# A change to a kernel

A Trainium2 kernel in raw Bass. Each change is traced through the code before it is run; then its result is given, and at the end why.

## The inputs

The reference program's inputs, by name, type and shape:

~~~text
x: float32 [4, 512, 256]
cond_2048: float32 [4, 512]
mask_BxSx1_fk1: float32 [4, 512, 1]
mask_BxS_ff1: float32 [4, 512]
L0_cond_ln_w: float32 [256]
L0_cond_ln_b: float32 [256]
L0_cond_Wq: float32 [256, 256]
L0_cond_bq: float32 [256]
L0_cond_Wk: float32 [256, 256]
L0_cond_bk: float32 [256]
L0_cond_Wv: float32 [256, 256]
L0_cond_bv: float32 [256]
L0_cond_W_emb: float32 [512, 512]
L0_cond_b_emb: float32 [512]
L0_cond_ln2_w: float32 [256]
L0_cond_ln2_b: float32 [256]
L0_cond_W_out: float32 [256, 256]
L0_cond_b_out: float32 [256]
L1_cond_norm_w: float32 [256]
L1_cond_norm_b: float32 [256]
L1_cond_q_w: float32 [256, 256]
L1_cond_q_b: float32 [256]
L1_cond_k_w: float32 [256, 256]
L1_cond_k_b: float32 [256]
L1_cond_v_w: float32 [256, 256]
L1_cond_v_b: float32 [256]
L1_cond_emb_w: float32 [512, 512]
L1_cond_emb_b: float32 [512]
L1_cond_sb_norm_w: float32 [256]
L1_cond_sb_norm_b: float32 [256]
L1_cond_out_w: float32 [256, 256]
L1_cond_out_b: float32 [256]
~~~

## The kernel

This version passes the check below. Parts that the changes do not touch are left out, as marked.

~~~python
from contextlib import ExitStack
import numpy as np
import concourse.bass as bass
from concourse import mybir
P = 128
B, T, D, TE = 4, 512, 256, 512
NT = T // P
KT = D // P
H0, DH0 = 8, 32
H1, DH1 = 16, 16
G, HG = 4, 4
EPS = 1e-5
MASKED = 1.0e6
N_COLS = 46
SPLIT = 6 * DH1
R_MASK = SPLIT
R_MAX = R_MASK + 3
K_MAX = R_MAX
K_EXP = R_MAX + 2
PROBS = 2
PLACES_Q = (slice(0, 3), slice(3, 5), slice(5, 6))
PLACES_K = (slice(1, 6, 2), slice(2, 5, 2), slice(0, 1))
F32 = mybir.dt.float32
BF16 = mybir.dt.bfloat16
ALU = mybir.AluOpType
ACT = mybir.ActivationFunctionType
AX = mybir.AxisListType
class Signal:
    def __init__(self, sem, per_batch):
        self.sem, self.per_batch = sem, per_batch
    def at(self, b, k):
        return b * self.per_batch + k
class Chain:
    def __init__(self, engine, steps, b):
        self.engine, self.steps, self.b, self.k = engine, steps, b, 0
    def __call__(self, instruction):
        self.k += 1
        instruction.then_inc(self.steps.sem, 1)
        self.engine.wait_ge(self.steps.sem, self.steps.at(self.b, self.k))
def build(nc, a, out):
    with ExitStack() as ctx:
        def sb(name, shape, dt=F32):
            return ctx.enter_context(nc.sbuf_tensor(name, shape, dt))
        def sem(name):
            return ctx.enter_context(nc.semaphore(name))
        def counted(name, per_batch):
            return Signal(sem(name), per_batch)
        consts = sb("consts", [P, 2 * P])
        ident = consts[:, 0:P]
        block_diag = consts[:, P:2 * P]
        ident_bf = sb("ident_bf", [P, P], BF16)
        w_qv0 = sb("w_qv0", [P, KT, 2 * D])
        w_k0 = sb("w_k0", [P, KT, D])
        w_out = [sb(f"w_out{i}", [P, KT, D]) for i in range(2)]
        w_q1 = sb("w_q1", [P, KT, D])
        w_k1 = sb("w_k1", [P, KT, D])
        w_v1 = sb("w_v1", [P, KT, D])
        probs = sb("probs", [P, PROBS, HG, T])
        cols = sb("cols", [P, N_COLS])
        pair = lambda k: cols[:, k:k + 2 * KT].rearrange("p (i f) -> p i f", f=KT)
        ln_w, ln_b, ln2_w, ln2_b = (pair(2 * KT * k) for k in range(4))
        b_emb = cols[:, 16:24].rearrange("p (i o) -> p i o", o=4)
        bias_col_in = cols[:, 24:30].rearrange("p (i f) -> p i f", f=KT)
        cond = cols[:, 30:46].rearrange("p (c b) -> p c b", b=B)
        ln_b_wide = sb("ln_b_wide", [P, 2, KT, P])
        bias_col = sb("bias_col", [P, 3, KT])
        vec = sb("vec", [P, 5 * D])
        bias_qv0_in = vec[:, 0:2 * D]
        bias_v1_in = vec[:, 2 * D:3 * D]
        bias_out = vec[:, 3 * D:5 * D].rearrange("p (i d) -> p i d", i=2)
        bias_qv0 = sb("bias_qv0", [P, 2 * D])
        bias_v1 = sb("bias_v1", [P, D])
        cond_tanh = sb("cond_tanh", [P, TE // P, B])
        cond_t = sb("cond_t", [P, TE // P, B])
        emb = sb("emb", [P, 2, 4, B])
        emb_s1 = sb("emb_s1", [P, 2, KT, B])
        emb_t = sb("emb_t", [P, 2, KT, B])
        by_batch = sb("by_batch", [P, 16, B])
        film = by_batch[:, 0:8, :].rearrange("p (i c f) b -> p i c f b", i=2, c=2)
        minus_half = sb("minus_half", [P, NT])
        eps_col = sb("eps_col", [P, NT])
        x = sb("x", [P, B, NT, D])
        xn = [sb("xn_in", [P, NT, D]), sb("xn_mid", [P, NT, D])]
        xn_t = sb("xn_t", [P, KT, T])
        stats = [sb(f"stats{i}", [P, NT, 6]) for i in range(2)]
        mean_var = [sb(f"mean_var{i}", [P, NT, 2]) for i in range(2)]
# ... lines 87 to 89 left out
        film_now = sb("film_now", [P, 2 * KT])
        mask_now = sb("mask_now", [P, NT])
        half_h = sb("half_h", [P, KT, T])
        tanh_h = sb("tanh_h", [P, KT, T])
        y = sb("y", [P, NT, D])
        mask1_part = sb("mask1_part", [B, 3, T], BF16)
        qk = sb("qk", [P, KT, 2, T])
        qk_rest = sb("qk_rest", [P, KT, 2, T])
        qk_part = sb("qk_part", [P, 3, KT, 2, T], BF16)
        w_emb = [v.rearrange("p (c n) -> p c n", c=TE // P) for v in (
            qk[:, :, :, :].rearrange("p f s t -> p (f s t)"),
            qk_part[:, 0:2, :, :, :].rearrange("p a f s t -> p (a f s t)").bitcast(F32))]
        mask1_wide = qk_rest[0:B, :, :, :].rearrange("p f s t -> p (f s) t")
        mask1_rows, mask1_rest = mask1_wide[:, 0, :], mask1_wide[:, 1:4, :]
        q_stack = sb("q_stack", [P, H1, T], BF16)
        k_stack = sb("k_stack", [P, H1, T], BF16)
        v_sum = sb("v_sum", [P, NT, D])
        v1 = sb("v1", [P, NT, H1, 32])
        row_max = sb("row_max", [P, G, NT, HG])
        max_rest = sb("max_rest", [P, G, NT, HG])
        max_part = sb("max_part", [P, G, NT, 2, HG], BF16)
        max_row = sb("max_row", [2 * HG, G, T], BF16)
        o_sb = sb("o_sb", [P, 2, T])
        o_rec = sb("o_rec", [P, G, NT, HG])
        probs_room = probs[:, :, :, :].rearrange("p a b t -> p (a b t)")
# ... lines 115 to 128 left out
        ps = ctx.enter_context(nc.psum_tensor("ps", [P, 8, 512], F32))
        scratch = nc.dram_tensor("scratch", (KT, 2, SPLIT, P // DH1, T), BF16, kind="Internal").ap()
        mask1_scratch = nc.dram_tensor("mask1_scratch", (B, 3, T), BF16, kind="Internal").ap()
        SCORES = 0
        MAXIMA = 3
        OUTPUT = 5
        TURNED = 6
        SIDE = 7
        loads = ("cols", "ident", "x_first", "w_k0_qv0", "vectors", "masks", "w_qkv1", "w_emb", "w_out", "x_rest")
        loaded = {name: sem(f"loaded_{name}") for name in loads}
        s_tanh_c, s_cond_t, s_wide, s_ident_bf = sem("s_tanh_c"), sem("s_cond_t"), sem("s_wide"), sem("s_ident_bf")
        s_bias0_ps, s_weights0, s_bias1_ps, s_setup = sem("s_bias0_ps"), sem("s_weights0"), sem("s_bias1_ps"), sem("s_setup")
        s_setup_pool, s_setup_dve = sem("s_setup_pool"), sem("s_setup_dve")
        s_v1_clear, s_bias1_read = sem("s_v1_clear"), sem("s_bias1_read")
        s_mask_parts, s_mask_kept = sem("s_mask_parts"), sem("s_mask_kept")
        stats_ready = [counted(f"stats_ready{i}", 1) for i in range(4)]
        rstd_ready = [counted(f"rstd_ready{i}", 1) for i in range(4)]
        xn_ready = [counted(f"xn_ready{i}", NT) for i in range(4)]
        tp_ready = [counted(f"tp_ready{i}", KT) for i in range(4)]
        xnt_ready = [counted(f"xnt_ready{i}", KT) for i in range(2)]
        half_ready = [counted(f"half_ready{i}", KT) for i in range(2)]
        tanh_ready = [counted(f"tanh_ready{i}", 1) for i in range(2)]
        silu_ready = [counted(f"silu_ready{i}", KT) for i in range(2)]
        out_ps = [counted(f"out_ps{i}", 2) for i in range(2)]
        plus_ready = [counted(f"plus_ready{i}", 1) for i in range(2)]
        x_ready = [counted(f"x_ready{i}", 2) for i in range(2)]
        mask0_loaded = counted("mask0_loaded", 16)
# ... lines 156 to 201 left out
        dve_post = counted("dve_post", 2)
        mask_now_ready = counted("mask_now_ready", 1)
        pool_norm = [counted(f"pool_norm{i}", 1) for i in range(4)]
        SETUP_POOL = 4
        STEPS = G * NT
        XN_PRE, QK_AT, XN_POST, OUT_AT, V_AT = (1, 2), ((3, 4), (7, 8)), (5, 6), (9, 10), (11, 12)
        SECOND_PART = (6, 10)
        block = ctx.enter_context(nc.Block())
        rows = lambda v: v.rearrange("(c p) n -> p c n", p=P)
        tokens_of = lambda b: x[:, bass.ds(b, 1), :, :].rearrange("p a n d -> p (a n) d")
        def first(b):
            return isinstance(b, int) and b == 0
        TURN_AT, ATT_AT, Y_AT, APPLY_AT, XN_AT, SILU_AT, LAST_AT = 0, 1, 2, 3, 4, 5, 6
        def layer0(engine, stage_a, both):
            stage_a(0)
            with engine.Fori(0, B - 1) as b:
                both(b)
        def maxima_at(pre, att_b, s):
            g, m = divmod(s + 2 + NT, HG)
            if g < G:
                return (att_b, g, m)
            return (pre, g - G, m)
        def rows_turned_at(pre, att_b, s):
            if s % NT != 2:
                return (None, 0)
            return (att_b, s // NT + 1) if s // NT + 1 < G else (pre, 0)
        def layer1(engine, turn, last_b):
            turn(0, None, None, last_b)
            turn(1, 0, None)
            with engine.Fori(1, B - 1) as b:
                turn(b + 1, b, b - 1)
            turn(None, B - 1, B - 2)
            turn(None, None, B - 1)
        @block.sync
        def _(sp):
            def load(name, dst, src):
                sp.dma_start(dst, src).then_inc(loaded[name], 16)
            def load_mask(b):
                sp.dma_start(mask0_wide[:, :], a["mask_BxSx1_fk1"][b].rearrange("t a -> a t").to_broadcast([P, T])
                             ).then_inc(mask0_loaded.sem, 16)
            load("cols", cols[:, :], a["cols"])
# ... lines 243 to 245 left out
            load("w_k0_qv0", w_qv0[:, :, D:2 * D], rows(a["L0_cond_Wv"]))
            load("ident", consts[:, :], a["consts"])
            load("vectors", vec[:, :], a["vectors"].rearrange("(a n) -> a n", a=1).to_broadcast([P, 5 * D]))
            load_mask(0)
# ... lines 250 to 265 left out
            def keep(b, f, part):
                ready = (part0_ready, part1_ready, part2_ready)[part]
                for side, places in enumerate((PLACES_Q[part], PLACES_K[part])):
                    to = scratch[f, side].rearrange("(j l) h t -> (l h) j t", j=6)[:, places, :]
                    n = len(range(*places.indices(6)))
                    if side == 0:
                        sp.wait_ge(ready.sem, ready.at(b, f + 1))
                    sp.dma_start(to, qk_part[:, part, f, side, :].unsqueeze(1).to_broadcast([P, n, T])
                                 ).then_inc(part_kept[f].sem, 16)
            def load_stack(b, g):
                f, h = divmod(g * HG, P // DH1)
                sp.wait_ge(part_kept[f].sem, part_kept[f].at(b, 6 * 16))
                for side, stack in enumerate((q_stack, k_stack)):
                    sp.dma_start(stack[0:SPLIT, g * HG:(g + 1) * HG, :], scratch[f, side, :, h:h + HG, :]
                                 ).then_inc(stack_loaded[g].sem, 16)
                sp.dma_start(k_stack[R_MASK:R_MASK + 3, g * HG:(g + 1) * HG, :],
                             mask1_scratch[bass.ds(b, 1)].rearrange("a r t -> r a t").to_broadcast([3, HG, T])
                             ).then_inc(stack_loaded[g].sem, 16)
            def load_max(b, g):
                sp.wait_ge(max_row_ready.sem, max_row_ready.at(b, g + 1))
                for part in range(2):
                    r = R_MAX + part
                    sp.dma_start(q_stack[r:r + 1, g * HG:(g + 1) * HG, :],
                                 max_row[part * HG:(part + 1) * HG, g, :]).then_inc(max_loaded[g].sem, 16)
# ... lines 290 to 328 left out
        def _(pool):
            k0 = [0]
            def link(instruction):
                k0[0] += 1
                instruction.then_inc(s_setup_pool, 1)
                pool.wait_ge(s_setup_pool, k0[0])
            link(nc.gpsimd.memset(minus_half[:, :], -0.5))
            link(nc.gpsimd.memset(eps_col[:, :], EPS))
            def clear():
                link(nc.gpsimd.memset(q_stack[SPLIT:P, :, :], 1.0))
                link(nc.gpsimd.memset(k_stack[SPLIT:P, :, :], 1.0))
                assert k0[0] == SETUP_POOL
                pool.wait_ge(loaded["masks"], 2 * 16)
                link(nc.gpsimd.tensor_scalar(mask1_rest[:, 0, :], mask1_rows, 1.0, MASKED, ALU.subtract, ALU.mult))
                link(nc.gpsimd.tensor_copy(mask1_part[:, 0, :], mask1_rest[:, 0, :]))
# ... lines 344 to 347 left out
            def norm(i, b):
                m = i % 2
                pool.wait_ge(stats_ready[i].sem, stats_ready[i].at(b, 1))
                nc.gpsimd.tensor_tensor(var_eps[m][:, :], mean_var[m][:, :, 1], eps_col[:, :], ALU.add).then_inc(pool_norm[i].sem, 1)
                pool.wait_ge(pool_norm[i].sem, pool_norm[i].at(b, 1))
                nc.gpsimd.tensor_tensor(rstd[m][:, :], var_eps[m][:, :], minus_half[:, :], ALU.pow).then_inc(rstd_ready[i].sem, 1)
            def plus_bias(layer, b):
                pool.wait_ge(xn_ready[2 * layer].sem, xn_ready[2 * layer].at(b, NT))
                nc.gpsimd.tensor_tensor(spare[:, 4:5], eps_col[:, 0:1], eps_col[:, 0:1], ALU.add)
                nc.gpsimd.tensor_tensor(tokens_of(b), tokens_of(b), bias_out[:, layer:layer + 1, :].to_broadcast([P, NT, D]),
                                        ALU.add).then_inc(plus_ready[layer].sem, 1)
            def stage_a(b):
                norm(0, b)
                pool.wait_ge(loaded["vectors"], 16)
                plus_bias(0, b)
                pool.wait_ge(plus_ready[0].sem, plus_ready[0].at(b, 1))
                clear()
                pool.wait_ge(loaded["x_rest"], 16)
            def both(b):
                norm(0, b + 1)
                plus_bias(0, b + 1)
                norm(1, b)
            layer0(pool, stage_a, both)
            def split(b, f):
                pool.wait_ge(part0_ready.sem, part0_ready.at(b, f + 1))
                nc.gpsimd.tensor_tensor(qk_rest[:, f, :, :], qk[:, f, :, :], qk_part[:, 0, f, :, :], ALU.subtract
                                        ).then_inc(rest_ready.sem, 1)
                pool.wait_ge(part1_ready.sem, part1_ready.at(b, f + 1))
                nc.gpsimd.tensor_tensor(qk_part[:, 2, f, :, :], qk_rest[:, f, :, :], qk_part[:, 1, f, :, :], ALU.subtract
                                        ).then_inc(part2_ready.sem, 1)
            def last_b(s):
                if s == Y_AT:
                    norm(1, B - 1)
# ... lines 381 to 394 left out
        def _(act):
            act.wait_ge(loaded["cols"], 16)
            nc.scalar.activation(cond_tanh[:, :, :], cond, ACT.Tanh, scale=0.5).then_inc(s_tanh_c, 1)
            def take_xn_t(layer, b, f, bank):
                act.wait_ge(tp_ready[2 * layer].sem, tp_ready[2 * layer].at(b, f + 1))
                nc.scalar.copy(xn_t[:, f, :], ps[:, bank, :]).then_inc(xnt_ready[layer].sem, 1)
            def modulate(layer, b, f, bank):
                act.wait_ge(tp_ready[2 * layer + 1].sem, tp_ready[2 * layer + 1].at(b, f + 1))
                nc.scalar.activation(half_h[:, f, :], ps[:, bank, :], ACT.Identity, bias=film_now[:, KT + f:KT + f + 1],
                                     scale=film_now[:, f:f + 1]).then_inc(half_ready[layer].sem, 1)
            def tanh(layer, b):
                act.wait_ge(half_ready[layer].sem, half_ready[layer].at(b, KT))
                nc.scalar.activation(tanh_h[:, :, :], half_h[:, :, :], ACT.Tanh).then_inc(tanh_ready[layer].sem, 1)
            def a_exp_k(b):
                for f in range(KT):
                    act.wait_ge(k_max_ready.sem, k_max_ready.at(b, f + 1))
                    nc.scalar.activation(k_exp[:, f, :], k_exp[:, f, :], ACT.Exp, bias=k_negmax[:, f:f + 1],
                                         accum_out=k_sum[:, f:f + 1]).then_inc(k_exp_ready.sem, 1)
            def a_exp_q(b):
                act.wait_ge(q_cent_ready.sem, q_cent_ready.at(b, 1))
                nc.scalar.activation(q_exp, qv[:, :, 0:D], ACT.Exp).then_inc(q_exp_ready.sem, 1)
            def b_take(b, bank):
                act.wait_ge(k_tok_ps.sem, k_tok_ps.at(b, 1))
                nc.scalar.copy(k_tok[:, :, :], ps[:, bank:bank + 2, :]).then_inc(k_tok_ready.sem, 1)
                act.wait_ge(q_t_ps.sem, q_t_ps.at(b, 1))
                nc.scalar.copy(q_t[:, :, :], ps[:, bank + 2:bank + 4, :]).then_inc(q_t_ready.sem, 1)
            def take_xn(b):
                for f in range(KT):
                    take_xn_t(0, b, f, f)
            def modulated(b, bank):
                for f in range(KT):
                    modulate(0, b, f, bank + f)
                tanh(0, b)
            def stage_a(b):
                take_xn(b)
                a_exp_k(b)
                a_exp_q(b)
            def both(b):
                b_take(b, 4)
                take_xn(b + 1)
                a_exp_k(b + 1)
                modulated(b, 4)
                a_exp_q(b + 1)
            layer0(act, stage_a, both)
            def last_b(s):
                if s == TURN_AT:
                    b_take(B - 1, 0)
                if s == XN_AT:
                    modulated(B - 1, 0)
            def take_qk(b, f, side):
                act.wait_ge(qk_ps.sem, qk_ps.at(b, 2 * f + side + 1))
                nc.scalar.activation(qk[:, f, side, :], ps[:, SIDE, :], ACT.Identity, bias=bias_col[:, 1 + side, f:f + 1]
                                     ).then_inc(qk_ready.sem, 1)
            def first_part(b, f):
                if not first(b):
                    act.wait_ge(part_kept[f].sem, part_kept[f].at(b - 1, 3 * 16))
                act.wait_ge(qk_ready.sem, qk_ready.at(b, 2 * f + 2))
                nc.scalar.copy(qk_part[:, 0, f, :, :], qk[:, f, :, :]).then_inc(part0_ready.sem, 1)
            def second_part(b, f):
                act.wait_ge(rest_ready.sem, rest_ready.at(b, f + 1))
                nc.scalar.copy(qk_part[:, 1, f, :, :], qk_rest[:, f, :, :]).then_inc(part1_ready.sem, 1)
            def exponential(b, s, hh):
                u = HG * s + hh
                act.wait_ge(s_ps.sem, s_ps.at(b, u + 1))
                if s >= PROBS:
                    act.wait_ge(probs_used.sem, probs_used.at(b, s - PROBS + 1))
                elif not first(b):
                    act.wait_ge(probs_used.sem, probs_used.at(b - 1, STEPS + s - PROBS + 1))
                nc.scalar.activation(probs[:, s % PROBS, hh, :], ps[:, SCORES + u % 3, :], ACT.Exp
                                     ).then_inc(probs_ready.sem, 1)
            def take_o(b, g):
                act.wait_ge(probs_used.sem, probs_used.at(b, NT * (g + 1)))
                if g >= 2:
                    act.wait_ge(o_tp_ps.sem, o_tp_ps.at(b, g - 1))
                elif not first(b):
                    act.wait_ge(o_tp_ps.sem, o_tp_ps.at(b - 1, G + g - 1))
                nc.scalar.copy(o_sb[:, g % 2, :], ps[:, OUTPUT, :]).then_inc(o_copied.sem, 1)
            def read_side(pre, post, s):
                if post is not None and s in XN_POST:
# ... lines 474 to 486 left out
            def turn(pre, att_b, post, beside=lambda s: None):
                for s in range(STEPS):
                    beside(s)
                    for hh in range(HG):
                        if att_b is not None:
                            exponential(att_b, s, hh)
                        if hh == 0:
                            read_side(pre, post, s - 1)
                        if hh == 2 and att_b is not None and s in (4, 8, 12):
                            take_o(att_b, s // NT - 1)
                        if hh == 2 and post is not None and s == 0:
                            take_o(post, G - 1)
            layer1(act, turn, last_b)
        @block.vector
        def _(dve):
            k0 = [0]
            def link(instruction):
                k0[0] += 1
                instruction.then_inc(s_setup_dve, 1)
                dve.wait_ge(s_setup_dve, k0[0])
            def weights0():
                dve.wait_ge(loaded["cols"], 16)
                nc.vector.tensor_copy(ln_b_wide[:, :, :, :], ln_b[:, :, :].unsqueeze(3).to_broadcast([P, 2, KT, P])
                                      ).then_inc(s_wide, 1)
                dve.wait_ge(s_tanh_c, 1)
                link(nc.vector.scalar_tensor_tensor(cond_t[:, :, :], cond_tanh[:, :, :], 1.0, cond, ALU.add, ALU.mult))
                nc.vector.tensor_scalar(cond_t[:, :, :], cond_t[:, :, :], 0.5, None, ALU.mult).then_inc(s_cond_t, 1)
            def gains(layer, weights):
                for f in range(KT):
                    for wt in weights:
                        last = nc.vector.tensor_scalar(wt[:, f, :], wt[:, f, :], ln_w[:, layer, f:f + 1], None, ALU.mult)
                return last
            def biases0():
                dve.wait_ge(s_bias0_ps, 1)
                gains(0, (w_k0, w_qv0)).then_inc(s_weights0, 1)
                nc.vector.tensor_tensor(bias_col[:, 0, :], ps[:, 4, 0:KT], bias_col_in[:, 0, :], ALU.add)
                dve.wait_ge(loaded["vectors"], 16)
                link(nc.vector.tensor_tensor(bias_qv0[:, :], ps[:, 5, :], bias_qv0_in, ALU.add))
            def rest_of_setup():
                dve.wait_ge(loaded["ident"], 16)
                nc.vector.tensor_copy(ident_bf[:, :], ident).then_inc(s_ident_bf, 1)
                dve.wait_ge(s_bias1_ps, 1)
                nc.vector.tensor_tensor(bias_col[:, 1:3, :], ps[:, 4, 0:2 * KT].rearrange("p (i f) -> p i f", f=KT),
                                        bias_col_in[:, 1:3, :], ALU.add)
                nc.vector.tensor_tensor(bias_v1[:, :], ps[:, 5, 0:D], bias_v1_in, ALU.add
                                        ).then_inc(s_bias1_read, 1)
                link(gains(1, (w_q1, w_k1, w_v1)))
                link(nc.vector.tensor_tensor(emb[:, :, :, :], ps[:, 6, 0:2 * 4 * B].rearrange("p (i o b) -> p i o b", i=2, o=4),
                                             b_emb[:, :, :].unsqueeze(3).to_broadcast([P, 2, 4, B]), ALU.add))
                link(nc.vector.tensor_scalar(emb_s1[:, :, :, :], emb[:, :, 0:KT, :], 1.0, 0.5, ALU.add, ALU.mult))
                nc.vector.tensor_tensor(film[:, :, 0, :, :], emb_s1[:, :, :, :],
                                        ln2_w[:, :, :].unsqueeze(3).to_broadcast([P, 2, KT, B]), ALU.mult)
                link(nc.vector.tensor_tensor(emb_t[:, :, :, :], emb_s1[:, :, :, :],
                                             ln2_b[:, :, :].unsqueeze(3).to_broadcast([P, 2, KT, B]), ALU.mult))
                for i in range(2):
                    last = nc.vector.scalar_tensor_tensor(film[:, i, 1, :, :], emb[:, i, KT:2 * KT, :], 0.5,
                                                          emb_t[:, i, :, :], ALU.mult, ALU.add)
                last.then_inc(s_setup, 1)
                dve.wait_ge(s_setup, 1)
            def token_stats(i, src, n):
                return nc.vector.bn_stats(stats[i % 2][:, n, :], src[:, n, :])
            def mean_and_variance(i, b):
                m = i % 2
                nc.vector.tensor_copy(spare[:, i:i + 1], stats[m][:, 0, 0:1])
                for n in range(NT):
                    last = nc.vector.bn_aggr(mean_var[m][:, n, :], stats[m][:, n, :])
                last.then_inc(stats_ready[i].sem, 1)
            def norm_stats(i, b, src, step):
                for n in range(NT):
                    last = token_stats(i, src, n)
                step(last)
                mean_and_variance(i, b)
            def norm_tile(i, b, src, n):
                m = i % 2
                if n == 0:
                    dve.wait_ge(stats_ready[i].sem, stats_ready[i].at(b, 1))
                    dve.wait_ge(rstd_ready[i].sem, rstd_ready[i].at(b, 1))
                nc.vector.tensor_scalar(xn[m][:, n, :], src[:, n, :], mean_var[m][:, n, 0:1], rstd[m][:, n:n + 1],
                                        ALU.subtract, ALU.mult).then_inc(xn_ready[i].sem, 1)
            def norm_apply(i, b, src):
                for n in range(NT):
                    norm_tile(i, b, src, n)
            def silu(layer, b, f):
                if f == 0:
                    dve.wait_ge(tanh_ready[layer].sem, tanh_ready[layer].at(b, 1))
                nc.vector.scalar_tensor_tensor(tanh_h[:, f, :], tanh_h[:, f, :], 1.0, half_h[:, f, :],
                                               ALU.add, ALU.mult).then_inc(silu_ready[layer].sem, 1)
            def residual(layer, b, j, bank):
                if j == 0:
                    dve.wait_ge(plus_ready[layer].sem, plus_ready[layer].at(b, 1))
                dve.wait_ge(out_ps[layer].sem, out_ps[layer].at(b, j + 1))
                tiles = x[:, bass.ds(b, 1), 2 * j:2 * j + 2, :].rearrange("p a n d -> p (a n) d")
                nc.vector.tensor_tensor(tiles, ps[:, bank, :].rearrange("p (n d) -> p n d", d=D), tiles,
                                        ALU.add).then_inc(x_ready[layer].sem, 1)
            def this_batch(dst, first, count, b):
                return nc.vector.tensor_copy(dst, by_batch[:, first:first + count, bass.ds(b, 1)].rearrange("p a b -> p (a b)"))
            class A:
                def __init__(self, b):
                    self.b, self.step = b, Chain(dve, dve_a, b)
                def stats(self):
                    norm_stats(0, self.b, tokens_of(self.b), self.step)
                def apply(self):
                    norm_apply(0, self.b, tokens_of(self.b))
                    dve.wait_ge(mask0_loaded.sem, mask0_loaded.at(self.b, 16))
                    self.step(nc.vector.tensor_scalar(mask0_wide[:, :], mask0_wide[:, :], 1.0, MASKED, ALU.subtract, ALU.mult))
                def keys(self, f):
                    dve.wait_ge(k0_ps.sem, k0_ps.at(self.b, f + 1))
                    self.step(nc.vector.scalar_tensor_tensor(k_exp[:, f, :], ps[:, 2 + f, :], bias_col[:, 0, f:f + 1],
                                                             mask0_wide[:, :], ALU.add, ALU.add))
                    nc.vector.tensor_reduce(k_negmax[:, f:f + 1], k_exp[:, f, :], AX.X, ALU.max, negate=True
                                            ).then_inc(k_max_ready.sem, 1)
                    if f == KT - 1:
                        self.step(this_batch(mask_now[:, :], 8, NT, self.b))
                def take_qv(self, n):
                    dve.wait_ge(qv_ps.sem, qv_ps.at(self.b, n + 1))
                    nc.vector.tensor_tensor(qv[:, n, :], ps[:, n, :], bias_qv0[:, :], ALU.add).then_inc(qv_read.sem, 1)
                def centre(self):
                    dve.wait_ge(qv_read.sem, qv_read.at(self.b, NT))
                    q_in = qv[:, :, 0:D].rearrange("p n (h l) -> p n h l", l=DH0)
                    self.step(nc.vector.tensor_reduce(q_max[:, :, :], q_in, AX.X, ALU.max))
                    for n in range(NT):
                        last = nc.vector.tensor_tensor(q_in[:, n], q_in[:, n],
                                                       q_max[:, n, :].unsqueeze(2).to_broadcast([P, H0, DH0]), ALU.subtract)
                    last.then_inc(q_cent_ready.sem, 1)
                    for n in range(NT):
                        last = nc.vector.tensor_scalar(qv[:, n, D:2 * D], qv[:, n, D:2 * D], mask_now[:, n:n + 1], None, ALU.mult)
                    last.then_inc(v0_ready.sem, 1)
                def sums(self):
                    dve.wait_ge(q_exp_ready.sem, q_exp_ready.at(self.b, 1))
                    self.step(nc.vector.tensor_reduce(q_sum[:, :], q_exp.rearrange("p n (h l) -> p (n h) l", l=DH0), AX.X, ALU.add))
                    self.step(nc.vector.reciprocal(q_rec[:, :], q_sum[:, :]))
                    dve.wait_ge(k_exp_ready.sem, k_exp_ready.at(self.b, KT))
                    self.step(nc.vector.reciprocal(k_rec[:, :], k_sum[:, :]))
                    assert self.step.k == dve_a.per_batch, self.step.k
                    this_batch(film_now[:, :], 0, 2 * KT, self.b).then_inc(a_done.sem, 1)
            class Bst:
                def __init__(self, b, bank):
                    self.b, self.step, self.bank = b, Chain(dve, dve_b, b), bank
                def attention(self):
                    dve.wait_ge(att_ps.sem, att_ps.at(self.b, 1))
                    for f in range(KT):
                        last = nc.vector.scalar_tensor_tensor(att[:, f, :], ps[:, self.bank, f * P:(f + 1) * P], k_rec[:, f:f + 1],
                                                              block_diag, ALU.mult, ALU.mult)
                    last.then_inc(att_ready.sem, 1)
                def output(self):
                    dve.wait_ge(y_ps.sem, y_ps.at(self.b, 1))
                    self.step(nc.vector.tensor_tensor(y[:, :, :].rearrange("p n (h l) -> p (n h) l", l=DH0),
                                                      ps[:, self.bank + 2:self.bank + 4, :].rearrange("p n (h l) -> p (n h) l", l=DH0),
                                                      q_rec[:, :].unsqueeze(2).to_broadcast([P, NT * H0, DH0]), ALU.mult))
                    norm_stats(1, self.b, y, self.step)
                    assert self.step.k == dve_b.per_batch
                def apply(self):
                    norm_apply(1, self.b, y)
                def silu(self):
                    for f in range(KT):
                        silu(0, self.b, f)
                def residual(self):
                    for j in range(2):
                        residual(0, self.b, j, self.bank + 2 + j)
            def stage_a(b):
                weights0()
                st = A(b)
                dve.wait_ge(loaded["x_first"], 16)
                st.stats()
                biases0()
                st.apply()
                for f in range(KT):
                    if f == KT - 1:
                        dve.wait_ge(loaded["masks"], 2 * 16)
                    st.keys(f)
                for n in range(NT):
                    st.take_qv(n)
                st.centre()
                rest_of_setup()
                st.sums()
                dve.wait_ge(loaded["x_rest"], 16)
            def both(b):
                new, old = A(b + 1), Bst(b, 4)
                new.stats()
                old.attention()
                new.apply()
                old.output()
                new.keys(0)
                new.keys(1)
                old.apply()
                for n in range(NT):
                    new.take_qv(n)
                old.silu()
                new.centre()
                old.residual()
                new.sums()
            layer0(dve, stage_a, both)
            nc.vector.memset(v1[:, :, :, :], 0.0).then_inc(s_v1_clear, 1)
            dve.wait_ge(s_v1_clear, 1)
            nc.vector.memset(v1[:, :, :, DH1:DH1 + 1], 1.0)
            last_stage = Bst(B - 1, 0)
            def last_b(s):
                if s == ATT_AT:
                    last_stage.attention()
                if s == Y_AT:
                    last_stage.output()
                if s == APPLY_AT:
                    last_stage.apply()
                if s == SILU_AT:
                    last_stage.silu()
                if s == LAST_AT:
                    last_stage.residual()
            def maximum(b, g, m, n):
                i = (g * HG + m) * NT + n
                dve.wait_ge(a_ps.sem, a_ps.at(b, i + 1))
                nc.vector.tensor_reduce(row_max[:, g, n, m:m + 1], ps[:, MAXIMA + i % 2, :], AX.X, ALU.max
                                        ).then_inc(a_read.sem, 1)
            def split_max(b, g):
                step = Chain(dve, dve_att, b)
                step.k = 2 * g
                dve.wait_ge(a_read.sem, a_read.at(b, (g + 1) * HG * NT))
                step(nc.vector.tensor_scalar(max_part[:, g, :, 0, :], row_max[:, g, :, :], -1.0, None, ALU.mult))
                step(nc.vector.tensor_tensor(max_rest[:, g, :, :], row_max[:, g, :, :], max_part[:, g, :, 0, :], ALU.add))
                nc.vector.tensor_scalar(max_part[:, g, :, 1, :], max_rest[:, g, :, :], -1.0, None, ALU.mult
                                        ).then_inc(max_part_ready.sem, 1)
            def take_max_row(b, g):
                dve.wait_ge(max_row_ps.sem, max_row_ps.at(b, g + 1))
                if not first(b):
                    dve.wait_ge(max_loaded[g].sem, max_loaded[g].at(b - 1, 32))
                nc.vector.tensor_copy(max_row[:, g, :], ps[0:2 * HG, TURNED, 0:T // 2].bitcast(BF16)
                                      ).then_inc(max_row_ready.sem, 1)
# ... lines 713 to 722 left out
            def take_v(b, j):
                dve.wait_ge(v_ps.sem, v_ps.at(b, j + 1))
                nc.vector.tensor_tensor(v_sum[:, 2 * j:2 * j + 2, :], ps[:, SIDE, :].rearrange("p (n d) -> p n d", d=D),
                                        bias_v1[:, :].unsqueeze(1).to_broadcast([P, 2, D]), ALU.add
                                        ).then_inc(v_sum_ready.sem, 1)
                if j == 1:
                    this_batch(mask_now[:, :], 12, NT, b).then_inc(mask_now_ready.sem, 1)
            def mask_v(b, n):
                if n == 0:
                    dve.wait_ge(v_sum_ready.sem, v_sum_ready.at(b, 2))
                    dve.wait_ge(mask_now_ready.sem, mask_now_ready.at(b, 1))
                if not first(b):
                    dve.wait_ge(probs_used.sem, probs_used.at(b - 1, STEPS - NT + n + 1))
                nc.vector.tensor_scalar(v1[:, n, :, 0:DH1], v_sum[:, n, :].rearrange("p (h l) -> p h l", l=DH1),
                                        mask_now[:, n:n + 1], None, ALU.mult).then_inc(v1_ready.sem, 1)
            def read_side(pre, post, s):
                if post is not None and s in OUT_AT:
                    residual(1, post, OUT_AT.index(s), SIDE)
                if pre is not None and s in V_AT:
                    take_v(pre, V_AT.index(s))
# ... lines 743 to 792 left out
        def _(pe):
            mm = nc.tensor.matmul
            def bias_column(to, wt, layer):
                for o in range(KT):
                    for f in range(KT):
                        last = mm(to[:, o:o + 1], wt[:, f, o * P:(o + 1) * P], ln_b[:, layer, f:f + 1],
                                  start=(f == 0), stop=(f == KT - 1))
                return last
            def bias_row(to, wt, layer):
                for f in range(KT):
                    last = mm(to, ln_b_wide[:, layer, f, :], wt[:, f, :], start=(f == 0), stop=(f == KT - 1))
                return last
            def rest_of_setup():
                pe.wait_ge(qv_read.sem, 1)
                pe.wait_ge(loaded["w_emb"], 2 * 16)
                pe.wait_ge(s_cond_t, 1)
                for i in range(2):
                    for o in range(4):
                        for c in range(TE // P):
                            q = (i * 4 + o) * B
                            mm(ps[:, 6, q:q + B], w_emb[i][:, c, o * P:(o + 1) * P], cond_t[:, c, :],
                               start=(c == 0), stop=(c == TE // P - 1))
                pe.wait_ge(loaded["w_qkv1"], 3 * 16)
                bias_column(ps[:, 4, 0:KT], w_q1, 1)
                bias_column(ps[:, 4, KT:2 * KT], w_k1, 1)
                bias_row(ps[:, 5, 0:D], w_v1, 1).then_inc(s_bias1_ps, 1)
                pe.wait_ge(loaded["w_out"], 2 * 16)
                pe.wait_ge(s_bias1_read, 1)
            pe.wait_ge(loaded["cols"], 16)
            pe.wait_ge(s_wide, 1)
            pe.wait_ge(loaded["w_k0_qv0"], 3 * 16)
            bias_column(ps[:, 4, 0:KT], w_k0, 0)
            bias_row(ps[:, 5, :], w_qv0, 0).then_inc(s_bias0_ps, 1)
            pe.wait_ge(loaded["ident"], 16)
            def turn_xn(i, b, f, bank):
                for n in range(NT):
                    if f == 0:
                        pe.wait_ge(xn_ready[i].sem, xn_ready[i].at(b, n + 1))
                    last = nc.tensor.transpose(ps[:, bank, n * P:(n + 1) * P], xn[i % 2][:, n, f * P:(f + 1) * P], ident)
                last.then_inc(tp_ready[i].sem, 1)
            def turn_half(i, b, f, bank, half):
                for n in (2 * half, 2 * half + 1):
                    if f == 0:
                        pe.wait_ge(xn_ready[i].sem, xn_ready[i].at(b, n + 1))
                    last = nc.tensor.transpose(ps[:, bank, n * P:(n + 1) * P], xn[i % 2][:, n, f * P:(f + 1) * P], ident)
                if half == 1:
                    last.then_inc(tp_ready[i].sem, 1)
            def features(bank, wt, o):
                for f in range(KT):
                    last = mm(ps[:, bank, :], wt[:, f, o * P:(o + 1) * P], xn_t[:, f, :], start=(f == 0), stop=(f == KT - 1))
                return last
            def tokens(out_cols, left, wt, n, width):
                for f in range(KT):
                    last = mm(out_cols, left[:, f, n * P:(n + 1) * P], wt[:, f, 0:width], start=(f == 0), stop=(f == KT - 1))
                return last
            def project_out(layer, b, j, bank):
                pe.wait_ge(silu_ready[layer].sem, silu_ready[layer].at(b, KT))
                for n in (2 * j, 2 * j + 1):
                    last = tokens(ps[:, bank, (n % 2) * D:(n % 2 + 1) * D], tanh_h, w_out[layer], n, D)
                last.then_inc(out_ps[layer].sem, 1)
            def a_turn(b):
                for f in range(KT):
                    turn_xn(0, b, f, f)
            def a_keys(b):
                pe.wait_ge(xnt_ready[0].sem, xnt_ready[0].at(b, KT))
                for o in range(KT):
                    features(2 + o, w_k0, o).then_inc(k0_ps.sem, 1)
            def a_qv(b, tiles):
                for n in tiles:
                    if n >= 2:
                        pe.wait_ge(k_max_ready.sem, k_max_ready.at(b, n - 1))
                    tokens(ps[:, n, :], xn_t, w_qv0, n, 2 * D).then_inc(qv_ps.sem, 1)
# ... lines 865 to 877 left out
            def b_attention(b, bank):
                pe.wait_ge(k_tok_ready.sem, k_tok_ready.at(b, 1))
                pe.wait_ge(v0_ready.sem, v0_ready.at(b, 1))
                for f in range(KT):
                    for n in range(NT):
                        last = mm(ps[:, bank, f * P:(f + 1) * P], k_tok[:, n, f * P:(f + 1) * P],
                                  qv[:, n, D + f * P:D + (f + 1) * P], start=(n == 0), stop=(n == NT - 1))
                last.then_inc(att_ps.sem, 1)
            def b_output(b, bank):
                pe.wait_ge(att_ready.sem, att_ready.at(b, 1))
                pe.wait_ge(q_t_ready.sem, q_t_ready.at(b, 1))
                for n in range(NT):
                    for f in range(KT):
                        c = (n % 2) * D + f * P
                        last = mm(ps[:, bank + 2 + n // 2, c:c + P], q_t[:, f, n * P:(n + 1) * P], att[:, f, :], start=True, stop=True)
                last.then_inc(y_ps.sem, 1)
            def b_turn_xn(b, bank):
                for f in range(KT):
                    turn_xn(1, b, f, bank + f)
            def b_project(b, bank):
                for j in range(2):
                    project_out(0, b, j, bank + 2 + j)
            def stage_a(b):
                a_turn(b)
                pe.wait_ge(s_weights0, 1)
                a_keys(b)
                a_qv(b, range(NT))
                rest_of_setup()
            def both(b):
                b_turn(b, 4)
                b_attention(b, 4)
                a_turn(b + 1)
                b_output(b, 4)
                a_keys(b + 1)
                a_qv(b + 1, (0, 1))
                b_turn_xn(b, 4)
                a_qv(b + 1, (2, 3))
                b_project(b, 4)
# ... lines 916 to 932 left out
            def maximum(b, g, m, n):
# ... lines 934 to 941 left out
                mm(ps[:, MAXIMA + i % 2, :], q_stack[0:K_MAX, h, n * P:(n + 1) * P], k_stack[0:K_MAX, h, :],
                   start=True, stop=True).then_inc(a_ps.sem, 1)
            def turn_max(b, g):
                pe.wait_ge(max_part_ready.sem, max_part_ready.at(b, g + 1))
# ... lines 946 to 955 left out
            def scores(b, s, hh):
# ... lines 957 to 965 left out
                mm(ps[:, SCORES + u % 3, :], k_stack[0:K_EXP, g * HG + hh, m * P:(m + 1) * P], q_stack[0:K_EXP, g * HG + hh, :],
                   start=True, stop=True).then_inc(s_ps.sem, 1)
            def weigh(b, s):
                g, m = divmod(s, NT)
# ... lines 970 to 981 left out
            def turn_o(b, g):
# ... lines 983 to 991 left out
                last.then_inc(o_tp_ps.sem, 1)
            def side(pre, post, s, half):
                if pre is not None:
                    if s in XN_PRE:
# ... lines 996 to 1045 left out
            def turn(pre, att_b, post, beside=lambda s: None):
                for s in range(STEPS):
                    beside(s)
                    b, g, m = maxima_at(pre, att_b, s)
                    for hh in range(HG):
# ... lines 1051 to 1069 left out
                        if hh == 3:
                            side(pre, post, s, 0)
            layer1(pe, turn, last_b)
_INS = ['x', 'mask_BxSx1_fk1', 'mask_BxS_ff1', 'L0_cond_Wq', 'L0_cond_Wk', 'L0_cond_Wv', 'L0_cond_W_emb', 'L0_cond_W_out',
        'L1_cond_q_w', 'L1_cond_k_w', 'L1_cond_v_w', 'L1_cond_emb_w', 'L1_cond_out_w']
def kernel(**inputs):
    import numpy as np
    import concourse.bacc as bacc
    from concourse.bass_utils import run_bass_kernel_spmd
    nc = bacc.Bacc("TRN2", target_bir_lowering=False, num_devices=1)
    arrays = {name: np.ascontiguousarray(inputs[name]) for name in _INS}
    by_feature = lambda v: v.reshape(*v.shape[:-1], KT, P // DH1, DH1).swapaxes(-1, -2).reshape(v.shape)
    for name in ("L1_cond_q_w", "L1_cond_k_w"):
        arrays[name] = np.ascontiguousarray(by_feature(inputs[name]))
    column = lambda *names: [inputs[n].reshape(-1, P).T for n in names]
    pairs = (("ln_w", "norm_w"), ("ln_b", "norm_b"), ("ln2_w", "sb_norm_w"), ("ln2_b", "sb_norm_b"), ("b_emb", "emb_b"))
    arrays["cols"] = np.ascontiguousarray(np.concatenate(
        [c for p0, p1 in pairs for c in column("L0_cond_" + p0, "L1_cond_" + p1)]
        + column("L0_cond_bk") + [by_feature(inputs[n]).reshape(-1, P).T for n in ("L1_cond_q_b", "L1_cond_k_b")]
        + [inputs["cond_2048"].reshape(B, TE // P, P).transpose(2, 1, 0).reshape(P, -1)], axis=1))
    arrays["mask_cols"] = np.ascontiguousarray(np.concatenate(
        [inputs[n].reshape(B, NT, P).transpose(2, 1, 0) for n in ("mask_BxSx1_fk1", "mask_BxS_ff1")], axis=1))
    arrays["vectors"] = np.concatenate([inputs[n] for n in (
        "L0_cond_bq", "L0_cond_bv", "L1_cond_v_b", "L0_cond_b_out", "L1_cond_out_b")])
    arrays["consts"] = np.concatenate([np.eye(P, dtype=np.float32),
                                       np.kron(np.eye(P // DH0, dtype=np.float32), np.ones((DH0, DH0), np.float32))], axis=1)
    aps = {name: nc.dram_tensor(f"in_{name}", v.shape, mybir.dt.from_np(v.dtype), kind="ExternalInput").ap()
           for name, v in arrays.items()}
    out = nc.dram_tensor("out_0", (B, T, D), F32, kind="ExternalOutput").ap()
    build(nc, aps, out)
    r = run_bass_kernel_spmd(nc, [{f"in_{name}": v for name, v in arrays.items()}], core_ids=[0])
    return r.results[0]["out_0"]
~~~

## The check

Each version is built for the chip and then run in the instruction-level simulator with its race detector on. The run must end, and the outputs must be finite and agree with the reference within bounds. A version can fail by a data race, a semaphore race, a deadlock, NaN or inf, wrong values, a read of memory that it has not written, or a refusal by the build. The simulator fills memory that was never written with NaN and refuses most reads of bytes that still belong to an earlier tile.

## Change 1, to the kernel above

~~~diff
--- before.py
+++ after.py
@@ -45,9 +45,11 @@
             return ctx.enter_context(nc.semaphore(name))
         def counted(name, per_batch):
             return Signal(sem(name), per_batch)
-        consts = sb("consts", [P, 2 * P])
+        consts = sb("consts", [P, 2 * P + B + 2])
         ident = consts[:, 0:P]
         block_diag = consts[:, P:2 * P]
+        sum_batches = consts[:, 2 * P:2 * P + B]
+        sum_sides = consts[:, 2 * P + B:2 * P + B + 2]
         ident_bf = sb("ident_bf", [P, P], BF16)
         w_qv0 = sb("w_qv0", [P, KT, 2 * D])
         w_k0 = sb("w_k0", [P, KT, D])
@@ -71,7 +73,7 @@
         bias_qv0 = sb("bias_qv0", [P, 2 * D])
         bias_v1 = sb("bias_v1", [P, D])
         cond_tanh = sb("cond_tanh", [P, TE // P, B])
-        cond_t = sb("cond_t", [P, TE // P, B])
+        cond_t = sb("cond_t", [P, TE // P, 32])
         emb = sb("emb", [P, 2, 4, B])
         emb_s1 = sb("emb_s1", [P, 2, KT, B])
         emb_t = sb("emb_t", [P, 2, KT, B])
@@ -99,6 +101,7 @@
         w_emb = [v.rearrange("p (c n) -> p c n", c=TE // P) for v in (
             qk[:, :, :, :].rearrange("p f s t -> p (f s t)"),
             qk_part[:, 0:2, :, :, :].rearrange("p a f s t -> p (a f s t)").bitcast(F32))]
+        cond_part, bias_part = tanh_h, half_h[:, 0, 0:D]
         mask1_wide = qk_rest[0:B, :, :, :].rearrange("p f s t -> p (f s) t")
         mask1_rows, mask1_rest = mask1_wide[:, 0, :], mask1_wide[:, 1:4, :]
         q_stack = sb("q_stack", [P, H1, T], BF16)
@@ -140,6 +143,7 @@
         s_bias0_ps, s_weights0, s_bias1_ps, s_setup = sem("s_bias0_ps"), sem("s_weights0"), sem("s_bias1_ps"), sem("s_setup")
         s_setup_pool, s_setup_dve = sem("s_setup_pool"), sem("s_setup_dve")
         s_v1_clear, s_bias1_read = sem("s_v1_clear"), sem("s_bias1_read")
+        s_part_ps, s_part = sem("s_part_ps"), sem("s_part")
         s_mask_parts, s_mask_kept = sem("s_mask_parts"), sem("s_mask_kept")
         stats_ready = [counted(f"stats_ready{i}", 1) for i in range(4)]
         rstd_ready = [counted(f"rstd_ready{i}", 1) for i in range(4)]
@@ -211,7 +215,7 @@
         tokens_of = lambda b: x[:, bass.ds(b, 1), :, :].rearrange("p a n d -> p (a n) d")
         def first(b):
             return isinstance(b, int) and b == 0
-        TURN_AT, ATT_AT, Y_AT, APPLY_AT, XN_AT, SILU_AT, LAST_AT = 0, 1, 2, 3, 4, 5, 6
+        TURN_AT, ATT_AT, Y_AT, APPLY_AT, XN_AT, SILU_AT, LAST_AT = 0, 2, 4, 4, 6, 7, 9
         def layer0(engine, stage_a, both):
             stage_a(0)
             with engine.Fori(0, B - 1) as b:
@@ -428,6 +432,11 @@
             def stage_a(b):
                 take_xn(b)
                 a_exp_k(b)
+                for i in range(2):
+                    act.wait_ge(s_part_ps, i + 1)
+                    nc.scalar.copy(cond_part[:, i, :], ps[:, 6 + i, :]).then_inc(s_part, 1)
+                act.wait_ge(s_part_ps, 3)
+                nc.scalar.copy(bias_part, ps[:, 5, 0:D]).then_inc(s_part, 1)
                 a_exp_q(b)
             def both(b):
                 b_take(b, 4)
@@ -509,8 +518,10 @@
                 nc.vector.tensor_copy(ln_b_wide[:, :, :, :], ln_b[:, :, :].unsqueeze(3).to_broadcast([P, 2, KT, P])
                                       ).then_inc(s_wide, 1)
                 dve.wait_ge(s_tanh_c, 1)
-                link(nc.vector.scalar_tensor_tensor(cond_t[:, :, :], cond_tanh[:, :, :], 1.0, cond, ALU.add, ALU.mult))
-                nc.vector.tensor_scalar(cond_t[:, :, :], cond_t[:, :, :], 0.5, None, ALU.mult).then_inc(s_cond_t, 1)
+                link(nc.vector.memset(cond_t[:, :, :], 0.0))
+                now = cond_t[:, :, 0:B]
+                link(nc.vector.scalar_tensor_tensor(now, cond_tanh[:, :, :], 1.0, cond, ALU.add, ALU.mult))
+                nc.vector.tensor_scalar(now, now, 0.5, None, ALU.mult).then_inc(s_cond_t, 1)
             def gains(layer, weights):
                 for f in range(KT):
                     for wt in weights:
@@ -526,13 +537,14 @@
                 dve.wait_ge(loaded["ident"], 16)
                 nc.vector.tensor_copy(ident_bf[:, :], ident).then_inc(s_ident_bf, 1)
                 dve.wait_ge(s_bias1_ps, 1)
-                nc.vector.tensor_tensor(bias_col[:, 1:3, :], ps[:, 4, 0:2 * KT].rearrange("p (i f) -> p i f", f=KT),
+                nc.vector.tensor_tensor(bias_col[:, 1:3, :], ps[:, 4, 32:32 + 2 * KT].rearrange("p (i f) -> p i f", f=KT),
                                         bias_col_in[:, 1:3, :], ALU.add)
-                nc.vector.tensor_tensor(bias_v1[:, :], ps[:, 5, 0:D], bias_v1_in, ALU.add
+                nc.vector.tensor_tensor(bias_v1[:, :], ps[:, 5, D:2 * D], bias_v1_in, ALU.add)
+                nc.vector.tensor_tensor(emb[:, :, :, :], ps[:, 4, 0:2 * 4 * B].rearrange("p (i o b) -> p i o b", i=2, o=4),
+                                             b_emb[:, :, :].unsqueeze(3).to_broadcast([P, 2, 4, B]), ALU.add
                                         ).then_inc(s_bias1_read, 1)
                 link(gains(1, (w_q1, w_k1, w_v1)))
-                link(nc.vector.tensor_tensor(emb[:, :, :, :], ps[:, 6, 0:2 * 4 * B].rearrange("p (i o b) -> p i o b", i=2, o=4),
-                                             b_emb[:, :, :].unsqueeze(3).to_broadcast([P, 2, 4, B]), ALU.add))
+                dve.wait_ge(s_bias1_read, 1)
                 link(nc.vector.tensor_scalar(emb_s1[:, :, :, :], emb[:, :, 0:KT, :], 1.0, 0.5, ALU.add, ALU.mult))
                 nc.vector.tensor_tensor(film[:, :, 0, :, :], emb_s1[:, :, :, :],
                                         ln2_w[:, :, :].unsqueeze(3).to_broadcast([P, 2, KT, B]), ALU.mult)
@@ -587,6 +599,7 @@
                     norm_stats(0, self.b, tokens_of(self.b), self.step)
                 def apply(self):
                     norm_apply(0, self.b, tokens_of(self.b))
+                def mask(self):
                     dve.wait_ge(mask0_loaded.sem, mask0_loaded.at(self.b, 16))
                     self.step(nc.vector.tensor_scalar(mask0_wide[:, :], mask0_wide[:, :], 1.0, MASKED, ALU.subtract, ALU.mult))
                 def keys(self, f):
@@ -648,8 +661,9 @@
                 st = A(b)
                 dve.wait_ge(loaded["x_first"], 16)
                 st.stats()
+                st.apply()
                 biases0()
-                st.apply()
+                st.mask()
                 for f in range(KT):
                     if f == KT - 1:
                         dve.wait_ge(loaded["masks"], 2 * 16)
@@ -665,6 +679,7 @@
                 new.stats()
                 old.attention()
                 new.apply()
+                new.mask()
                 old.output()
                 new.keys(0)
                 new.keys(1)
@@ -807,15 +822,25 @@
                 pe.wait_ge(loaded["w_emb"], 2 * 16)
                 pe.wait_ge(s_cond_t, 1)
                 for i in range(2):
+                    for c in range(TE // P):
+                        last = mm(ps[32 * c:32 * c + 32, 6 + i, :], cond_t[:, c, :], w_emb[i][:, c, :], start=True, stop=True)
+                    last.then_inc(s_part_ps, 1)
+                pe.wait_ge(loaded["w_qkv1"], 3 * 16)
+                bias_row(ps[:, 5, D:2 * D], w_v1, 1)
+                for side, wt in enumerate((w_q1, w_k1)):
+                    for f in range(KT):
+                        c = KT * side + f
+                        last = mm(ps[32 * c:32 * c + 32, 5, 0:D], ln_b_wide[:, 1, f, 0:32], wt[:, f, :], start=True, stop=True)
+                last.then_inc(s_part_ps, 1)
+                for i in range(2):
+                    pe.wait_ge(s_part, i + 1)
                     for o in range(4):
-                        for c in range(TE // P):
-                            q = (i * 4 + o) * B
-                            mm(ps[:, 6, q:q + B], w_emb[i][:, c, o * P:(o + 1) * P], cond_t[:, c, :],
-                               start=(c == 0), stop=(c == TE // P - 1))
-                pe.wait_ge(loaded["w_qkv1"], 3 * 16)
-                bias_column(ps[:, 4, 0:KT], w_q1, 1)
-                bias_column(ps[:, 4, KT:2 * KT], w_k1, 1)
-                bias_row(ps[:, 5, 0:D], w_v1, 1).then_inc(s_bias1_ps, 1)
+                        q = (i * 4 + o) * B
+                        mm(ps[:, 4, q:q + B], cond_part[:, i, o * P:(o + 1) * P], sum_batches, start=True, stop=True)
+                pe.wait_ge(s_part, 3)
+                for o in range(KT):
+                    last = mm(ps[:, 4, 32 + o:32 + 2 * KT:KT], bias_part[:, o * P:(o + 1) * P], sum_sides, start=True, stop=True)
+                last.then_inc(s_bias1_ps, 1)
                 pe.wait_ge(loaded["w_out"], 2 * 16)
                 pe.wait_ge(s_bias1_read, 1)
             pe.wait_ge(loaded["cols"], 16)
@@ -1091,8 +1116,10 @@
         [inputs[n].reshape(B, NT, P).transpose(2, 1, 0) for n in ("mask_BxSx1_fk1", "mask_BxS_ff1")], axis=1))
     arrays["vectors"] = np.concatenate([inputs[n] for n in (
         "L0_cond_bq", "L0_cond_bv", "L1_cond_v_b", "L0_cond_b_out", "L1_cond_out_b")])
-    arrays["consts"] = np.concatenate([np.eye(P, dtype=np.float32),
-                                       np.kron(np.eye(P // DH0, dtype=np.float32), np.ones((DH0, DH0), np.float32))], axis=1)
+    row = np.arange(P)
+    arrays["consts"] = np.concatenate([
+        row[:, None] == row, row[:, None] // DH0 == row // DH0, row[:, None] % 32 == np.arange(B),
+        (row[:, None] % 32 == 0) & (row[:, None] // 32 // KT == np.arange(2))], axis=1).astype(np.float32)
     aps = {name: nc.dram_tensor(f"in_{name}", v.shape, mybir.dt.from_np(v.dtype), kind="ExternalInput").ap()
            for name, v in arrays.items()}
     out = nc.dram_tensor("out_0", (B, T, D), F32, kind="ExternalOutput").ap()
~~~

### Trace

1. The hunks, in order.
 - `consts` grows from 256 to 262 columns, with views `sum_batches` (256:260) and `sum_sides` (260:262).
 - `cond_t` grows from [P,4,4] to [P,4,32].
 - `cond_part` aliases `tanh_h` [P,2,512]; `bias_part` aliases `half_h[:, 0, 0:256]`.
 - Semaphores `s_part_ps` and `s_part` are new.
 - The `*_AT` constants become 0, 2, 4, 4, 6, 7, 9.
 - ScalarE `stage_a` gets three copies out of banks 6, 7, 5.
 - VectorE `weights0` gets a memset; `rest_of_setup` reads bank 4 columns 32:36 and 0:32, and bank 5 columns 256:512.
 - `mask` is split from `apply`; `stage_a` runs `apply` before `biases0`.
 - TensorE `rest_of_setup` is rewritten. The host `consts` gets six more columns.

2. `consts` shapes. The host array has 128+128+4+2 = 262 columns, and `sb("consts", [P, 2 * P + B + 2])` is 128 + 128 + 4 + 2 = 262. `load("ident", consts[:, :], a["consts"])` moves all of it. The concatenated parts are boolean [128,128], [128,128], [128,4], [128,2], cast to float32. `row[:, None] // 32 // KT == np.arange(2)` is [128,2], and the `&` with [128,1] broadcasts. Growth in SBUF is 24 bytes for `consts` and 448 for `cond_t`. The total cannot be formed from the printed lines, and the growth is small.

3. `cond_t` in `weights0`. The memset covers 128 columns per partition and is linked, so the `scalar_tensor_tensor` into `now` starts after it. That one is linked too before `tensor_scalar(now, now, ...)`, whose increment gives `s_cond_t` = 1. `now` is [P,4,4], `cond` is [P,4,4], `cond_tanh` [P,4,4]. `link` counts in program order with k0, and no constant asserts the VectorE setup count in the printed lines, so the extra link is harmless. TensorE waits `s_cond_t` >= 1 before reading; VectorE reached that increment after the memset had been waited for.

4. Partial matmuls on TensorE: `mm(ps[32 * c:32 * c + 32, 6 + i, :], cond_t[:, c, :], w_emb[i][:, c, :], start=True, stop=True)`. Stationary [128,32], moving [128,512], output 32 partitions by 512 fp32, one bank. Output start partitions are 0, 32, 64, 96, legal column tiles. All have K = 128, so the row group is the same. Each `start` clears its own quadrant of the bank only, as the Trainium skill's PSUM page measures; nothing accumulates across them. Columns 4..31 of `cond_t` are zero, so rows beyond four in each quadrant are zeros, written and finite. `w_emb[0]` is `qk` viewed [P,(2*2*512)=2048] as [P,4,512]: right. `w_emb[1]` is 2*2*2*512 bf16 = 4096 bf16, or 2048 fp32: unchanged.

5. Are banks 6 and 7 free at that time? Stage A of TensorE uses banks 0, 1 for `a_turn`, 2, 3 for `a_keys`, 0..3 for `a_qv`, and 4, 5 for layer-0 biases. `pe.wait_ge(qv_read.sem, 1)` means VectorE has begun taking `qv` out of PSUM, hence passed `biases0`, which linked the bank 5 read. The bank 4 read `bias_col[:, 0, :]` is not itself linked but precedes on VectorE; its later consumer `keys` runs before `take_qv`. VectorE reads in FIFO order, and `qv_read` at 1 comes from an instruction several behind, so the bank 4 read is complete. No printed line uses banks 6 or 7 before this.

6. Is `tanh_h` or `half_h` in use by anyone in stage A? `half_h` is written by `modulate`, called in `both` and later, on ScalarE after `stage_a`. `tanh_h` is written in `tanh(0, b)`, the same engine. Readers of `cond_part` and `bias_part` are TensorE in `rest_of_setup`. Does the first `modulate` follow those reads? It waits `tp_ready[1]`, which TensorE increments in `b_turn_xn`, issued after `rest_of_setup` in TensorE program order, and matmuls complete in program order. `tanh` waits `half_ready` at KT, later still. Closed by `act.wait_ge(tp_ready[2 * layer + 1].sem, ...)`.

7. The ScalarE to TensorE handshake. `s_part_ps`: i=0 gives 1, i=1 gives 2, and the side loop's `last` gives 3. ScalarE waits 1, 2, 3 and increments `s_part` to 1, 2, 3. TensorE waits `s_part` >= 1, 2, 3. ScalarE's increments come from three copies of one FIFO engine, one waiter, values in order. Could `s_part` >= 1 be met by a different increment? The second copy cannot complete before the first on a strict FIFO queue. The TensorE increments likewise complete in program order.

8. Deadlock across engines. ScalarE order in stage A: `take_xn`, `a_exp_k`, the three copies, `a_exp_q`. TensorE before `s_part_ps`: `a_turn`, `a_keys`, `a_qv(range(4))`, then `wait qv_read >= 1`. `a_qv` n=2, 3 need `k_max_ready` 1 and 2, from VectorE `keys`. Those need `k0_ps`, then `masks`. VectorE `take_qv` needs `qv_ps`; the first gives `qv_read`. VectorE then does `centre`, which gives `q_cent_ready`, then `rest_of_setup`, waiting `s_bias1_ps`. That needs ScalarE's copies, which wait only on TensorE. TensorE needs `w_emb`, `w_qkv1` loads. ScalarE's `a_exp_k` needs `k_max_ready` only. Then `a_exp_q` needs `q_cent_ready`, independent. VectorE `sums` waits `q_exp_ready` after `rest_of_setup`; ScalarE gets there after the copies. No cycle, unless a load waits on something moved: the queue lines 250 to 265 are left out, and the `w_emb` load is unchanged there.

9. `biases0` moved after `st.apply()`. TensorE: `bias_column`, `bias_row` signal `s_bias0_ps`, then wait `ident`, `a_turn` waits `xn_ready`, then `s_weights0`. `apply` waits `stats_ready`, `rstd_ready` (GpSimd `norm`), neither depending on `s_bias0_ps`. `biases0` contains `dve.wait_ge(loaded["vectors"], 16)`, and GpSimd's `plus_bias(0, 0)` waits `vectors` and `xn_ready[0]` at NT itself. No cycle. `gains(0, ...)` needs the TensorE bias reads done, held by `s_bias0_ps`. `bias_col[:, 0, :]` is written unlinked and read in `keys`, with the linked `bias_qv0` between, then `mask`. The linked wait, on a later FIFO instruction, covers it.

10. `mask` Chain counts. In the old stage A the order of `self.step` calls was stats, mask, keys. It is still so: `stats`, then `mask`, then keys(0), keys(1). In `both`, `new.mask()` sits immediately after `new.apply()`. The count is unchanged, so `dve_a.per_batch` still matches. The `s_weights0` increment is on the last gain; same as before.

11. `mm(ps[32 * c:32 * c + 32, 5, 0:D], ln_b_wide[:, 1, f, 0:32], wt[:, f, :], start=True, stop=True)` for c = 0..3. Bank 5 also receives `bias_row(ps[:, 5, D:2 * D], ...)`, a two-matmul group over 128 partitions and columns 256:512, finished before. The later `start` clears bits of the bank but not data, so columns 256:512 keep their sums. Does anyone then accumulate there? No. Rows of c: all 32 rows equal the q or k bias partial. `ln_b_wide` [P,2,KT,P] sliced 0:32 is [128,32].

12. Same-bank clash on bank 5. ScalarE reads `ps[:, 5, 0:D]` after `s_part_ps` >= 3. VectorE reads `ps[:, 5, D:2 * D]` after `s_bias1_ps`, raised after TensorE waited `s_part` >= 3, thus after ScalarE's copy finished. No overlap. Between ScalarE's bank 6/7 reads and TensorE's writes: writes to 7 while 6 is read, different banks. TensorE writes bank 4 while ScalarE reads 5 to 7. Bank 4 is read by VectorE only after `s_bias1_ps`.

13. Sums: `mm(ps[:, 4, q:q + B], cond_part[:, i, o * P:(o + 1) * P], sum_batches, start=True, stop=True)`. Partition p = 32c+b of `cond_part` holds chunk c's product for batch b. `sum_batches[p, b] = (p % 32 == b)`, so the result sums over c for feature o*128+m: correct. q runs (0..7)*4, columns 0..31. `bias_part`: `sum_sides[p, s]` is one at p = 0, 32 for s=0 (c // 2 = 0) and p = 64, 96 for s=1. That adds f=0,1 of q, then of k: correct. Output columns `32 + o:32 + 2 * KT:KT` are 32+o, 34+o: for o=0 columns 32, 34; o=1 slice 33:36:2 gives 33, 35. Two columns each, matching N=2. VectorE reads `32:36` rearranged (i f): i=0 holds 32, 33 and i=1 holds 34, 35. This fits.

14. Successive `start` matmuls in bank 4 clear bits only; none accumulates, so columns are stable. Could unwritten data be seen? Read columns 0:32 and 32:36 are all written. `cond_part` [128,2,512] is fully written from banks 6, 7, and `bias_part` from all four quadrants.

15. VectorE `rest_of_setup` after: `emb` carries `s_bias1_read`, and `dve.wait_ge(s_bias1_read, 1)` precedes `emb_s1`, which reads `emb`. The first two reads (bias_col, bias_v1) have no increment, but precede on the FIFO queue; TensorE's `pe.wait_ge(s_bias1_read, 1)` then guards banks 4, 5. `bias_col` and `bias_v1` are consumed much later, with `s_setup` between. Previously the bank 6 read of `emb` was unguarded by this wait; now it is in bank 4 and guarded. The `gains(1)` on weights follows `s_bias1_ps`, after all TensorE reads of `w_q1`, `w_k1`, `w_v1`.

16. `block_diag` slice is unchanged. `bias_col` for layer 0 still uses banks 4 and 5.

17. The `*_AT` constants. `last_b(s)` runs in `turn(0, None, None, last_b)` before step s. VectorE calls: attention at 2, output and apply... APPLY_AT = Y_AT = 4, so both `if`s fire, output before apply. GpSimd's `last_b` norms at Y_AT. ScalarE: `b_take` at 0, `modulated` at 6. VectorE `silu` at 7, `residual` at 9. Order on each engine is unchanged. Does residual at LAST_AT = 9 still precede the layer-1 statistics of batch B-1? Those belong to `turn(pre=3)`, which is a later turn. But `turn(0, ...)` has pre=0, whose side work uses steps `XN_PRE` (1, 2), `QK_AT` (3, 4), (7, 8), `V_AT` (11, 12), using SIDE bank 7, while the last stage uses banks 0 to 3.

18. Is there a cross-engine cycle from new interleaving? With bank 0 the last stage uses 0..3; MAXIMA banks are 3 and 4, SCORES 0..2. In `turn(0, None, None)`, `maxima_at(0, None, s)` gives `divmod(s+6, 4)`: g reaches G=4 at s=10, so the maxima of batch 0 start at s=10, using bank 3. Before, LAST_AT was 6. At s=9 the residual reads banks 2 and 3; the projection on TensorE is at LAST_AT or SILU_AT in unseen lines. TensorE's maximum writes bank 3 from step 10, after `b_project` by order. Whether the write waits on `residual`'s read of bank 3 rests on TensorE lines left out. The value 9 sits just ahead of 10, so TensorE's projection remains before the maxima in program order if placed at or before 9.

19. VectorE waits at the new positions: `residual` at 9 needs `out_ps[0]`; TensorE's projection needs `silu_ready`, given at VectorE step 7. Meanwhile TensorE's `side` work for pre=0 at steps 7, 8 waits on ScalarE's `read_side`, and ScalarE's `modulated` at 6 needs `tp_ready[1]` from TensorE at about XN_AT, needing `xn_ready[1]` from VectorE at step 4. Each dependency points to an earlier or equal step. VectorE output at 4 needs `y_ps`, TensorE's `b_output` needing `att_ready` from VectorE step 2. `apply` at 4 waits `rstd_ready`, which GpSimd gives in its step 4 `norm(1, B - 1)`. If GpSimd's turn holds pre-work in steps 1 to 3, that depends on VectorE's pre-work at the same steps, ahead of 4. VectorE's `beside` runs ahead of that step's own work, and in the printed part it does not wait on later work.

20. `spare`, `stats[1]`, `mean_var[1]` and `xn[1]` are shared by index parity between `norm 1` and `norm 3`; norm 3 is for `post`, absent in turn 0. Layer-1 pre norm is index 2, sharing m=0 with norm 0, whose last use was in the loop. `film_now` and `half_h`/`tanh_h` belong to layer 0's last stage in that turn; `SECOND_PART` and `XN_POST` uses need `post`. `xn_t` of pre is written by ScalarE at unseen `read_side` steps, and the layer-0 last stage does not use `xn_t`. These close.

21. Weighing. The riskiest new access is ScalarE writing `cond_part` into `tanh_h`, closed by TensorE's in-order completion ahead of `tp_ready[1]`. The remaining risk is the step-table shift, whose bank 3 wait is not in the printed lines and whose TensorE `last_b` is left out; the printed parts give no fault. Forecast: the version is expected to pass.

Verdict before the run: it passes the check (chance of passing: 77 in 100).

### Result

The version passed the check.

## Why change 1 passed

A near version failed with a data race:

~~~text
PsumBankConflict: PSUM bank conflict (core 0): Activation READ(ps) and the earlier PE WRITE(ps) both use PSUM bank 5, partitions 0-31, and nothing orders them: the earlier instruction is PE instruction #40 and engine Activation is only synchronized with PE instructions through #38.
Prior Instruction I-2789 :  PE Matmult out=[dt.float32@ps_set+2816:[[4096, 128], [1, 256]]] in=[dt.float32@w_v1_set+256:[[512, 128], [1, 256]], dt.float32@ln_b_wide_set+384:[[512, 128], [1, 128]]] start_tensor_calc=False stop_tensor_calc=True tile_size=(128, 128) tile_position=(0, 0) 
[cut]
~~~

From that version to this one:

~~~diff
--- before.py
+++ after.py
@@ -827,4 +827,5 @@
                     last.then_inc(s_part_ps, 1)
                 pe.wait_ge(loaded["w_qkv1"], 3 * 16)
+                bias_row(ps[:, 5, D:2 * D], w_v1, 1)
                 for side, wt in enumerate((w_q1, w_k1)):
                     for f in range(KT):
@@ -832,5 +833,4 @@
                         last = mm(ps[32 * c:32 * c + 32, 5, 0:D], ln_b_wide[:, 1, f, 0:32], wt[:, f, :], start=True, stop=True)
                 last.then_inc(s_part_ps, 1)
-                bias_row(ps[:, 5, D:2 * D], w_v1, 1)
                 for i in range(2):
                     pe.wait_ge(s_part, i + 1)
~~~

The place most easily broken is bank 5 in TensorE's `rest_of_setup`. The change writes both halves of it: `bias_row(ps[:, 5, D:2 * D], w_v1, 1)`, then four 32-partition matmuls into `ps[32 * c:32 * c + 32, 5, 0:D]`. ScalarE then reads columns 0:256 with `nc.scalar.copy(bias_part, ps[:, 5, 0:D])` after `act.wait_ge(s_part_ps, 3)`.

What keeps it right is that `bias_row` is issued before the side loop whose `last.then_inc(s_part_ps, 1)` makes the third increment. The Trainium skill's TensorE page states that matmuls complete in program order, so a value of 3 means every bank 5 write is done. The next TensorE writes go to bank 4.

The near version put `bias_row` after that increment. The message names it: the prior matmul writes `ps_set+2816`, which is 5 × 512 + 256, from `w_v1`. It is PE #40, `start_tensor_calc=False`, so the second matmul of `bias_row`; ScalarE was ordered only through #38.

The columns are disjoint, 256:512 against 0:256, but the rule in the message is by bank and partitions. The skill's PSUM page agrees: a TensorE write and a ScalarE read of one bank and quadrant collide even at disjoint columns. No chip run is shown.

The trace in hindsight. The forecast was right. Steps 7, 11 and 12 together hold the deciding facts: in-order TensorE increments, `bias_row` "finished before", and ScalarE's read after `s_part_ps` >= 3. Step 12 never says that `bias_row` must precede the third increment, and step 21 ranks `cond_part` as riskiest.

Step 12 is false in "Bank 4 is read by VectorE only after `s_bias1_ps`": `biases0` also reads it, after `s_bias0_ps`; step 5 covers that read.

Step 20 is false in that `spare` is "shared by index parity": `spare[:, i:i+1]` gives norms 1 and 3 separate columns. It is also false in that `SECOND_PART` uses "need `post`": `load_stack` waits for all three parts of a batch, and the maxima of batch 0 start in turn 0, where `post` is None, so `second_part` serves `pre`.

Step 16 is loose: `bias_col[:, 0, :]` comes from bank 4 only, and bank 5 feeds `bias_qv0`.

Steps 17 to 20 lean on left-out turn, side and read_side lines; for this simulator run, the pass settles their doubts about bank 3 and the moved steps.

To carry over. When a change packs two results into one PSUM bank and another engine reads one of them, check that every matmul into that bank and quadrant, including those to other columns, is issued before the matmul carrying the increment that the reader waits for, or only after TensorE has waited for that read.
